# A change to a kernel

A Trainium2 kernel in raw Bass. Each change is traced through the code before it is run; then its result is given, and at the end why.

## The inputs

From the reference program:

~~~python
kernel_name = 'mk_dlrm_tower_d1_rec_r8_011a5e'
~~~

The reference program's inputs, by name, type and shape:

~~~text
r_dense_output: float32 [2048, 128]
ids: int32 [2048, 26]
tbl_0: float32 [1000, 128]
tbl_1: float32 [1250, 128]
tbl_2: float32 [12500, 128]
tbl_3: float32 [1250, 128]
tbl_4: float32 [125000, 128]
tbl_5: float32 [1250, 128]
tbl_6: float32 [12500, 128]
tbl_7: float32 [1000, 128]
tbl_8: float32 [1000, 128]
tbl_9: float32 [1250, 128]
tbl_10: float32 [1000, 128]
tbl_11: float32 [12500, 128]
tbl_12: float32 [1250, 128]
tbl_13: float32 [12500, 128]
tbl_14: float32 [1000, 128]
tbl_15: float32 [1250, 128]
tbl_16: float32 [12500, 128]
tbl_17: float32 [1000, 128]
tbl_18: float32 [1000, 128]
tbl_19: float32 [1000, 128]
tbl_20: float32 [12500, 128]
tbl_21: float32 [1250, 128]
tbl_22: float32 [1000, 128]
tbl_23: float32 [1000, 128]
tbl_24: float32 [1250, 128]
tbl_25: float32 [1000, 128]
W_top1: float32 [607, 512]
b_top1: float32 [512]
W_top2: float32 [512, 256]
b_top2: float32 [256]
W_top3: float32 [256, 1]
~~~

## The kernel

This version passes the check below.

~~~python
from contextlib import ExitStack
import concourse.bass as bass
from concourse import mybir
F32 = mybir.dt.float32
F32R = mybir.dt.float32r
U32 = mybir.dt.uint32
F16 = mybir.dt.float16
I32 = mybir.dt.int32
ALU = mybir.AluOpType
ACT = mybir.ActivationFunctionType
P = 128
D = 128
TABLE_ROWS = [1000, 1250, 12500, 1250, 125000, 1250, 12500, 1000, 1000, 1250, 1000, 12500, 1250,
              12500, 1000, 1250, 12500, 1000, 1000, 1000, 12500, 1250, 1000, 1000, 1250, 1000]
SELECTED = [0, 7, 8, 10, 14, 17, 18]
FETCHED = [f for f in range(len(TABLE_ROWS)) if f not in SELECTED]
SLOTS = [0] + [1 + f for f in SELECTED] + [1 + f for f in FETCHED]
F = len(SLOTS)
K_MAX = (F - 1) // 2
PAIRS = F * (F - 1) // 2
ZC = 3
ZK = PAIRS // ZC
SUB = 32
QUADS = P // SUB
GM = P - SUB + F
ROWS = 1000
CHUNKS = 8
CR = ROWS // CHUNKS
PARTS = 2
LEADING = 0xFFFFF000
STAGES = 4
RING = 3
NS = len(SELECTED)
NF = len(FETCHED)
S0 = 1 + NS
GROUP_SIZES = [4, 4, 4, 4, 2, 1]
GROUPS = [(S0 + sum(GROUP_SIZES[:g]), S0 + sum(GROUP_SIZES[:g + 1])) for g in range(len(GROUP_SIZES))]
NG = len(GROUPS)
assert GROUPS[-1][1] == F
GRAMS = 4
GB = SUB // GRAMS
TURNS = NG + 1
SKIPPED = 2
BANKS = 2
def group_turn(i, u, g):
    if isinstance(i, int) and i == 0:
        return SKIPPED + u * NG + g
    return i * (2 * TURNS) + (u * TURNS + (g + 1 if g else 0))
def pairs_turn(i, u, last=False):
    return i * (2 * TURNS) + (2 * TURNS + u if last else (u + 2) * TURNS + 1)
def turn_bank(u, g, first):
    return group_turn(0, u, g) % BANKS if first else (u * TURNS + (g + 1 if g else 0)) % BANKS
def pairs_bank(u, last):
    return pairs_turn(0, u, last) % BANKS
def pair_rows():
    first = {}
    n = D
    for a in range(F):
        for b in range(a + 1, F):
            first[a, b] = n
            n += 1
    rows = []
    for k in range(1, K_MAX + 1):
        for f in range(F):
            a, b = SLOTS[f], SLOTS[(f + k) % F]
            rows.append(first[min(a, b), max(a, b)])
    return rows
def tower(nc, dense_t, ids_fetched, ids_selected, tables, w1_pairs, w1_dense, w2, w3, b1, b2, out):
    B = dense_t.shape[1]
    H1 = w1_dense.shape[2]
    H2 = w2.shape[1]
    C1 = H1 // P
    N = 2 * P
    NP = B // N
    ROW = CHUNKS * D
    assert (C1, GRAMS, NG, NS) == (4, 4, 6, 7)
    with ExitStack() as ctx:
        def sb(name, shape, dt):
            return ctx.enter_context(nc.sbuf_tensor(name, shape, dt))
        def psum(name, shape):
            return ctx.enter_context(nc.psum_tensor(name, shape, F32))
        def sem(name):
            return ctx.enter_context(nc.semaphore(name))
        ident = sb("ident", [P, P], F32)
        row_i = sb("row_i", [CR, 1], I32)
        row_id = sb("row_id", [CR, 1], F32)
        w1z = sb("w1z", [ZK, ZC, H1], F32)
        w1ab = sb("w1ab", [P, 2, H1], F32)
        w1d = sb("w1d", [P, H1], F32)
        w2s = sb("w2s", [P, C1, H2], F32)
        b1s = sb("b1s", [P, C1], F32)
        w3s = sb("w3s", [P, H2], F32)
        b2s = sb("b2s", [P, H2], F32)
        parts = sb("parts", [CR, NS, PARTS, ROW], F32R)
        idx = sb("idx", [P, 2, NF], I32)
        rows = sb("rows", [P, 2, NF, D], F32)
        ids_b = sb("ids_b", [CR, NS, N], I32)
        ids_s = sb("ids_s", [CR, NS, N], F16)
        onehot = sb("onehot", [CR, RING, CHUNKS, N], F32R)
        staged = sb("staged", [P, S0, N], F32)
        feat = sb("feat", [P, 2, P, SUB], F32)
        gram = sb("gram", [P, 2, F, SUB], F32)
        z = sb("z", [P, 2, F + K_MAX, SUB], F32)
        pairs = sb("pairs", [P, 2, K_MAX, F], F32)
        zt = sb("zt", [P, ZC + 1, N], F32)
        h1 = sb("h1", [P, C1, N], F32)
        h2 = sb("h2", [P, 2, H2], F32)
        h2w = sb("h2w", [P, 2, H2], F32)
        y = sb("y", [P, B // P], F32)
        yt = sb("yt", [B // P, P], F32)
        staging = feat[0:CR, 1, :, :].rearrange("p s f -> p (s f)")
        tables_s = [staging[:, k * ROW:(k + 1) * ROW] for k in range(STAGES)]
        leading = [z[0:CR, :, :, :].rearrange("p u g f -> p (u g f)")[:, k * ROW:(k + 1) * ROW]
                   for k in range(2)]
        turn_ps = psum("turn_ps", [P, 2, 512])
        gram_ps = psum("gram_ps", [P, 2, GB * P])
        pick_ps = psum("pick_ps", [P, 512])[:, 0:N]
        mlp_ps = psum("mlp_ps", [P, 512])[:, 0:N]
        ids_in = [sem(f"ids_in{u}") for u in range(2)]
        rows_in = [[sem(f"rows_in{u}_{g}") for g in range(NG)] for u in range(2)]
        ids_b_in = sem("ids_b_in")
        staged_in = sem("staged_in")
        zt_in = sem("zt_in")
        table_in = [sem(f"table_in{o}") for o in range(NS)]
        w1z_in = sem("w1z_in")
        w1ab_in = sem("w1ab_in")
        mlp_in = sem("mlp_in")
        y_out = sem("y_out")
        pool_passed = sem("pool_passed")
        sp_passed = sem("sp_passed")
        ident_zero = sem("ident_zero")
        ident_done = sem("ident_done")
        row_i_done = sem("row_i_done")
        row_id_done = sem("row_id_done")
        feat_zero = sem("feat_zero")
        w1d_done = sem("w1d_done")
        leading_done = sem("leading_done")
        high_done = sem("high_done")
        low_done = sem("low_done")
        turned = sem("turned")
        turn_taken = sem("turn_taken")
        staged_taken = sem("staged_taken")
        ids_s_done = sem("ids_s_done")
        onehot_done = sem("onehot_done")
        picked = sem("picked")
        pick_taken = sem("pick_taken")
        grammed = sem("grammed")
        gram_taken = sem("gram_taken")
        z_done = sem("z_done")
        pairs_done = sem("pairs_done")
        hidden = sem("hidden")
        hidden_taken = sem("hidden_taken")
        second = sem("second")
        second_taken = sem("second_taken")
        scored = sem("scored")
        y_turned = sem("y_turned")
        yt_done = sem("yt_done")
        rows_free = TURNS * 2
        def columns(half):
            return slice(0, N) if half is None else slice(half * P, (half + 1) * P)
        block = ctx.enter_context(nc.Block())
        @block.sync
        def _(sp):
            def load_ids(i, u):
                sp.dma_start(idx[:, u, :], ids_fetched[bass.ds(i * N + u * P, P), :])\
                    .then_inc(ids_in[u], 16)
            def load_ids_b(i):
                sp.dma_start(ids_b[:, :, :], ids_selected[:, bass.ds(i * N, N)]
                             .rearrange("(a t) n -> a t n", a=1).to_broadcast([CR, NS, N]))\
                    .then_inc(ids_b_in, 16)
            def load_dense(i):
                sp.dma_start(staged[:, 0, :], dense_t[:, bass.ds(i * N, N)]).then_inc(staged_in, 16)
            def load_zt(i):
                sp.dma_start(zt[:, ZC, :], dense_t[:, bass.ds(i * N, N)]).then_inc(zt_in, 16)
            load_ids(0, 0)
            load_ids_b(0)
            def load_table(o):
                sp.dma_start(tables_s[o % STAGES], tables[SELECTED[o]].rearrange("(r c) d -> r (c d)", c=CHUNKS))\
                    .then_inc(table_in[o], 16)
            for o in range(STAGES):
                load_table(o)
                if o == 0:
                    load_ids(0, 1)
            load_dense(0)
            load_zt(0)
            for o in range(STAGES, NS):
                sp.wait_ge(low_done, o - STAGES + 1)
                load_table(o)
            sp.wait_ge(ids_s_done, 1)
            load_ids_b(1)
            sp.wait_ge(rows_in[0][NG // 2], 16 * (GROUPS[NG // 2][1] - GROUPS[NG // 2][0]))
            sp.dma_start(w1ab[:, :, :], w1_dense.rearrange("a k n -> k a n")).then_inc(w1ab_in, 16)
            sp.dma_start(w1z[:, :, :], w1_pairs.rearrange("(c k) n -> k c n", c=ZC)).then_inc(w1z_in, 16)
            sp.dma_start(w2s[:, :, :], w2.rearrange("(c k) n -> k c n", c=C1)).then_inc(mlp_in, 16)
            sp.dma_start(w3s[:, :], w3.to_broadcast([P, H2])).then_inc(mlp_in, 16)
            sp.dma_start(b1s[:, :], b1).then_inc(mlp_in, 16)
            sp.dma_start(b2s[:, :], b2.to_broadcast([P, H2])).then_inc(mlp_in, 16)
            last_group = 16 * (GROUPS[-1][1] - GROUPS[-1][0])
            def next_ids(i, u):
                sp.wait_ge(rows_in[u][NG - 1], i * last_group + last_group)
                sp.sem_inc(sp_passed, 1)
                load_ids(i + 1, u)
            def next_dense(i):
                sp.wait_ge(staged_taken, i * 2 + 2)
                sp.sem_inc(sp_passed, 1)
                load_dense(i + 1)
            def next_ids_b(i):
                sp.wait_ge(ids_s_done, i + 2)
                sp.sem_inc(sp_passed, 1)
                load_ids_b(i + 2)
            def pair(i):
                next_ids(i, 0)
                next_dense(i)
                next_ids(i, 1)
                sp.wait_ge(hidden, i * C1)
                sp.sem_inc(sp_passed, 1)
                load_zt(i)
            next_ids(0, 0)
            next_dense(0)
            next_ids(0, 1)
            next_ids_b(0)
            with sp.Fori(1, NP - 2) as i:
                pair(i)
                next_ids_b(i)
            pair(NP - 2)
            sp.wait_ge(hidden, (NP - 1) * C1)
            load_zt(NP - 1)
            sp.wait_ge(yt_done, 1)
            sp.dma_start(out.rearrange("(t p) a -> t (p a)", p=P), yt[:, :]).then_inc(y_out, 16)
            sp.wait_ge(y_out, 16)
        @block.gpsimd
        def _(pool):
            pool.memset(ident[:, :], 0.0).then_inc(ident_zero, 1)
            pool.wait_ge(ident_zero, 1)
            pool.affine_select(out=ident[:, :], in_=ident[:, :], compare_op=ALU.not_equal, fill=1.0,
                               base=0, pattern=[[-1, P]], channel_multiplier=1).then_inc(ident_done, 1)
            pool.iota(row_i[:, :], pattern=[[0, 1]], base=0, channel_multiplier=CHUNKS)\
                .then_inc(row_i_done, 1)
            with pool.Fori(0, NP) as i:
                for u in range(2):
                    pool.wait_ge(ids_in[u], i * 16 + 16)
                    pool.sem_inc(pool_passed, 1)
                    for g, (a, b) in enumerate(GROUPS):
                        pool.wait_ge(turned, i * (2 * TURNS) + (u * TURNS + g + SKIPPED + 1))
                        pool.sem_inc(pool_passed, 1)
                        for s in range(a, b):
                            n = s - S0
                            pool.indirect_dma_start(
                                rows[:, u, n, :], None, tables[FETCHED[n]],
                                bass.IndirectOffsetOnAxis(ap=idx[:, u, n:n + 1], axis=0))\
                                .then_inc(rows_in[u][g], 16)
        @block.tensor
        def _(pe):
            def turn_rows(i, u, g, first=False):
                a, b = GROUPS[g]
                bank = turn_bank(u, g, first)
                pe.wait_ge(rows_in[u][g], i * (16 * (b - a)) + 16 * (b - a))
                pe.wait_ge(turn_taken, group_turn(i, u, g) + 1)
                for s in range(a, b):
                    t = pe.transpose(turn_ps[:, bank, (s - a) * P:(s - a + 1) * P],
                                     rows[:, u, s - S0, :], ident[:, :])
                t.then_inc(turned, 1)
            def gram_blocks(i, u, c):
                if c == 0:
                    pe.wait_ge(turn_taken, group_turn(i, u, NG - 1) + (BANKS + 1))
                    pe.wait_ge(staged_taken, i * 2 + (u + 1))
                pe.wait_ge(gram_taken, i * (2 * GRAMS) + (u * GRAMS + c + 1))
                for k in range(GB):
                    j = c * GB + k
                    m = pe.matmul(gram_ps[0:GM, c % 2, k * P:k * P + QUADS * F]
                                  .rearrange("p (s g) -> p s g", s=QUADS),
                                  feat[:, u, j * QUADS:(j + 1) * QUADS, :].rearrange("d s f -> d (s f)")[:, 0:GM],
                                  feat[:, u, j * QUADS:(j + 1) * QUADS, 0:F],
                                  start=True, stop=True)
                m.then_inc(grammed, 1)
            def turn_pairs(i, u, last=False):
                pe.wait_ge(pairs_done, i * 2 + (u + 1))
                pe.wait_ge(turn_taken, pairs_turn(i, u, last) + 1)
                flat = pairs[:, u, :, :].rearrange("p k f -> p (k f)")
                for c in range(ZC):
                    t = pe.transpose(turn_ps[0:ZK, pairs_bank(u, last), c * P:(c + 1) * P],
                                     flat[:, c * ZK:(c + 1) * ZK], ident[:, :])
                t.then_inc(turned, 1)
            def pick(i, o):
                pe.wait_ge(onehot_done, i * NS + (o + 1))
                pe.wait_ge(pick_taken, i * NS + (o + 1))
                for c in range(CHUNKS):
                    for q in range(PARTS):
                        m = pe.matmul(pick_ps, parts[:, o, q, c * D:(c + 1) * D],
                                      onehot[:, o % RING, c, :], start=(c == 0 and q == 0),
                                      stop=(c == CHUNKS - 1 and q == PARTS - 1))
                m.then_inc(picked, 1)
            def layer1(i, n, ps=mlp_ps, half=None, last=False):
                x = columns(half)
                if n == 0:
                    pe.wait_ge(turn_taken, pairs_turn(i, 0 if half == 0 else 1, last) + (BANKS + 1))
                    pe.wait_ge(zt_in, i * 16 + 16)
                for c in range(ZC):
                    pe.matmul(ps[:, x], w1z[:, c, n * P:(n + 1) * P], zt[0:ZK, c, x],
                              start=(c == 0), stop=False)
                pe.matmul(ps[:, x], w1d[:, n * P:(n + 1) * P], zt[:, ZC, x],
                          start=False, stop=True).then_inc(hidden, 1)
            def layer1_in_turn(i, n):
                if n == 0:
                    pe.wait_ge(second_taken, i * 2 + 1)
                else:
                    pe.wait_ge(hidden_taken, i * C1 + n)
                layer1(i, n)
            def layer2(i, u, ps=mlp_ps):
                for c in range(C1):
                    m = pe.matmul(ps, h1[:, c, u * P:(u + 1) * P], w2s[:, c, :],
                                  start=(c == 0), stop=(c == C1 - 1))
                m.then_inc(second, 1)
            def layer2_in_turn(i, u):
                if u == 0:
                    pe.wait_ge(hidden_taken, i * C1 + C1)
                else:
                    pe.wait_ge(second_taken, i * 2 + 2)
                layer2(i, u)
            pe.sem_inc(turned, rows_free + SKIPPED)
            pe.wait_ge(ident_done, 1)
            for o in range(NS):
                if o < NG:
                    turn_rows(0, 0, o, first=True)
                pe.wait_ge(high_done, o + 1)
                pe.wait_ge(low_done, o + 1)
                pick(0, o)
            def pair(i, first=False):
                gram_blocks(i, 0, 0)
                turn_rows(i, 1, 0, first)
                gram_blocks(i, 0, 1)
                if not first:
                    turn_pairs(i - 1, 1)
                turn_rows(i, 1, 1, first)
                gram_blocks(i, 0, 2)
                if not first:
                    layer1_in_turn(i - 1, 0)
                turn_rows(i, 1, 2, first)
                gram_blocks(i, 0, 3)
                if not first:
                    layer1_in_turn(i - 1, 1)
                turn_rows(i, 1, 3, first)
                pick(i + 1, 0)
                if not first:
                    layer1_in_turn(i - 1, 2)
                turn_rows(i, 1, 4, first)
                pick(i + 1, 1)
                turn_rows(i, 1, 5, first)
                if not first:
                    layer1_in_turn(i - 1, 3)
                gram_blocks(i, 1, 0)
                pick(i + 1, 2)
                turn_rows(i + 1, 0, 0)
                gram_blocks(i, 1, 1)
                turn_pairs(i, 0)
                pick(i + 1, 3)
                turn_rows(i + 1, 0, 1)
                gram_blocks(i, 1, 2)
                pick(i + 1, 4)
                if not first:
                    layer2_in_turn(i - 1, 0)
                turn_rows(i + 1, 0, 2)
                gram_blocks(i, 1, 3)
                turn_rows(i + 1, 0, 3)
                pick(i + 1, 5)
                turn_rows(i + 1, 0, 4)
                pick(i + 1, 6)
                turn_rows(i + 1, 0, 5)
                if not first:
                    layer2_in_turn(i - 1, 1)
            pair(0, first=True)
            pe.wait_ge(w1z_in, 16)
            pe.wait_ge(w1d_done, 1)
            pe.wait_ge(mlp_in, 64)
            with pe.Fori(1, NP - 1) as i:
                pair(i)
            i = NP - 1
            gram_blocks(i, 0, 0)
            turn_rows(i, 1, 0)
            gram_blocks(i, 0, 1)
            turn_pairs(i - 1, 1)
            turn_rows(i, 1, 1)
            gram_blocks(i, 0, 2)
            pe.wait_ge(second_taken, (i - 1) * 2 + 1)
            layer1(i - 1, 0)
            turn_rows(i, 1, 2)
            gram_blocks(i, 0, 3)
            pe.wait_ge(pick_taken, NP * NS + 1)
            layer1(i - 1, 1, ps=pick_ps)
            turn_rows(i, 1, 3)
            pe.wait_ge(hidden_taken, (i - 1) * C1 + 1)
            layer1(i - 1, 2)
            turn_rows(i, 1, 4)
            pe.wait_ge(hidden_taken, (i - 1) * C1 + 2)
            layer1(i - 1, 3, ps=pick_ps)
            pe.wait_ge(hidden_taken, (i - 1) * C1 + C1)
            layer2(i - 1, 0)
            layer2(i - 1, 1, ps=pick_ps)
            turn_rows(i, 1, 5)
            gram_blocks(i, 1, 0)
            gram_blocks(i, 1, 1)
            turn_pairs(i, 0, last=True)
            gram_blocks(i, 1, 2)
            gram_blocks(i, 1, 3)
            pe.wait_ge(second_taken, i * 2)
            layer1(i, 0, half=0, last=True)
            pe.wait_ge(second_taken, i * 2 + 1)
            layer1(i, 1, ps=pick_ps, half=0)
            pe.wait_ge(hidden_taken, i * C1 + 1)
            layer1(i, 2, half=0)
            pe.wait_ge(hidden_taken, i * C1 + 2)
            layer1(i, 3, ps=pick_ps, half=0)
            turn_pairs(i, 1, last=True)
            pe.wait_ge(hidden_taken, i * C1 + C1)
            layer2(i, 0)
            layer1(i, 0, ps=pick_ps, half=1, last=True)
            pe.wait_ge(second_taken, i * 2 + 2)
            layer1(i, 1, half=1)
            pe.wait_ge(hidden_taken, (i + 1) * C1 + 1)
            layer1(i, 2, ps=pick_ps, half=1)
            pe.wait_ge(hidden_taken, (i + 1) * C1 + 2)
            layer1(i, 3, half=1)
            pe.wait_ge(hidden_taken, (i + 1) * C1 + C1)
            layer2(i, 1, ps=pick_ps)
            pe.wait_ge(scored, NP * 2)
            pe.transpose(mlp_ps[0:B // P, 0:P], y[:, :], ident[:, :]).then_inc(y_turned, 1)
        @block.vector
        def _(dve):
            def convert_ids(i):
                dve.wait_ge(ids_b_in, i * 16 + 16)
                dve.tensor_scalar(ids_s[:, :, :], ids_b[:, :, :], row_id[:, 0:1], None, ALU.subtract)\
                    .then_inc(ids_s_done, 1)
            def make_onehot(i, o, first=False):
                dve.wait_ge(ids_s_done, i + 1)
                if o >= RING:
                    dve.wait_ge(picked, i * NS + (o - RING + 1))
                elif not first:
                    before = max(k for k in range(NS) if k % RING == o)
                    dve.wait_ge(picked, i * NS - (NS - before - 1))
                for c in range(CHUNKS):
                    t = dve.tensor_scalar(onehot[:, o % RING, c, :], ids_s[:, o, :], float(c),
                                          None, ALU.is_equal)
                t.then_inc(onehot_done, 1)
            def make_parts(o):
                dve.wait_ge(table_in[o], 16)
                if o >= 2:
                    dve.wait_ge(high_done, o - 1)
                dve.tensor_scalar(leading[o % 2].bitcast(U32), tables_s[o % STAGES].bitcast(U32),
                                  LEADING, None, ALU.bitwise_and).then_inc(leading_done, 1)
                make_onehot(0, o, first=True)
                dve.wait_ge(leading_done, o + 1)
                dve.tensor_tensor(parts[:, o, 1, :], tables_s[o % STAGES], leading[o % 2], ALU.subtract)\
                    .then_inc(low_done, 1)
            def place_staged(i, u):
                dve.wait_ge(pick_taken, i * NS + (NS + 1))
                dve.wait_ge(staged_in, i * 16 + 16)
                dve.tensor_copy(feat[:, u, :, 0:S0].rearrange("d p s -> d s p"),
                                staged[:, :, u * P:(u + 1) * P]).then_inc(staged_taken, 1)
            def place_rows(i, u, g, first=False):
                a, b = GROUPS[g]
                dve.wait_ge(turned, group_turn(i, u, g) + (rows_free + 1))
                dve.tensor_copy(feat[:, u, :, a:b].rearrange("d p s -> d s p"),
                                turn_ps[:, turn_bank(u, g, first), 0:(b - a) * P]
                                .rearrange("d (s p) -> d s p", p=P)).then_inc(turn_taken, 1)
            def make_z(i, u):
                dve.wait_ge(gram_taken, i * (2 * GRAMS) + ((u + 1) * GRAMS + 2))
                dve.transpose(z[:, u, 0:F, :], gram[:, u, :, :])
                dve.transpose(z[:, u, F:F + K_MAX, :], gram[:, u, 0:K_MAX, :]).then_inc(z_done, 1)
                dve.wait_ge(z_done, i * 2 + (u + 3))
                flat = z[:, u, :, :].rearrange("p g f -> p (g f)")
                diagonals = bass.AP(flat.tensor, flat.offset + SUB,
                                    [list(flat.ap[0]), [SUB, K_MAX], [SUB + 1, F]])
                dve.tensor_copy(pairs[:, u, :, :], diagonals).then_inc(pairs_done, 1)
            def place_pairs(i, u, last=False):
                dve.wait_ge(turned, pairs_turn(i, u, last) + (rows_free + 1))
                dve.tensor_copy(zt[0:ZK, 0:ZC, u * P:(u + 1) * P].rearrange("k c (j s) -> k c s j", s=QUADS),
                                turn_ps[0:ZK, pairs_bank(u, last), 0:ZC * P]
                                .rearrange("k (c s j) -> k c s j", c=ZC, s=QUADS))\
                    .then_inc(turn_taken, 1)
            dve.sem_inc(turn_taken, BANKS + SKIPPED)
            for u in range(2):
                dve.memset(gram[:, u, :, :], 0.0).then_inc(z_done, 1)
            dve.memset(feat[:, 0, :, F:SUB], 0.0).then_inc(feat_zero, 1)
            dve.wait_ge(row_i_done, 1)
            dve.tensor_copy(row_id[:, :], row_i[:, :]).then_inc(row_id_done, 1)
            dve.wait_ge(row_id_done, 1)
            convert_ids(0)
            for o in range(NS):
                make_parts(o)
                if 1 <= o <= NG:
                    place_rows(0, 0, o - 1, first=True)
            place_staged(0, 0)
            dve.memset(feat[:, 1, :, F:SUB], 0.0).then_inc(feat_zero, 1)
            def score(i, u, ps=mlp_ps):
                dve.wait_ge(second, i * 2 + (u + 1))
                dve.tensor_tensor(h2[:, u, :], ps, b2s[:, :], ALU.add).then_inc(second_taken, 1)
                dve.wait_ge(second_taken, i * 2 + (u + 2))
                dve.scalar_tensor_tensor(h2w[:, u, :], h2[:, u, :], 0.0, w3s[:, :], ALU.max, ALU.mult,
                                         accum_out=y[:, bass.ds(i * 2 + u, 1)]).then_inc(scored, 1)
            def pair(i, first=False):
                place_staged(i, 1)
                convert_ids(i + 1)
                place_rows(i, 1, 0, first)
                make_onehot(i + 1, 0)
                if not first:
                    place_pairs(i - 1, 1)
                place_rows(i, 1, 1, first)
                make_onehot(i + 1, 1)
                place_rows(i, 1, 2, first)
                make_onehot(i + 1, 2)
                place_rows(i, 1, 3, first)
                make_z(i, 0)
                place_rows(i, 1, 4, first)
                place_rows(i, 1, 5, first)
                make_onehot(i + 1, 3)
                if first:
                    dve.wait_ge(w1ab_in, 16)
                    dve.tensor_tensor(w1d[:, :], w1ab[:, 0, :], w1ab[:, 1, :], ALU.add).then_inc(w1d_done, 1)
                place_rows(i + 1, 0, 0)
                make_onehot(i + 1, 4)
                place_pairs(i, 0)
                place_rows(i + 1, 0, 1)
                make_onehot(i + 1, 5)
                place_rows(i + 1, 0, 2)
                if not first:
                    score(i - 1, 0)
                make_onehot(i + 1, 6)
                place_rows(i + 1, 0, 3)
                place_rows(i + 1, 0, 4)
                place_rows(i + 1, 0, 5)
                place_staged(i + 1, 0)
                make_z(i, 1)
                if not first:
                    score(i - 1, 1)
            dve.sem_inc(second_taken, 1)
            pair(0, first=True)
            dve.wait_ge(mlp_in, 64)
            with dve.Fori(1, NP - 1) as i:
                pair(i)
            i = NP - 1
            place_staged(i, 1)
            place_rows(i, 1, 0)
            place_pairs(i - 1, 1)
            for g in range(1, 4):
                place_rows(i, 1, g)
            make_z(i, 0)
            place_rows(i, 1, 4)
            score(i - 1, 0)
            score(i - 1, 1, ps=pick_ps)
            place_rows(i, 1, 5)
            place_pairs(i, 0, last=True)
            make_z(i, 1)
            place_pairs(i, 1, last=True)
            score(i, 0)
            score(i, 1, ps=pick_ps)
            dve.wait_ge(y_turned, 1)
            dve.tensor_copy(yt[:, :], mlp_ps[0:B // P, 0:P]).then_inc(yt_done, 1)
        @block.scalar
        def _(act):
            def keep_grams(i, u, c):
                if c == 0:
                    act.wait_ge(z_done, i * 2 + (u + 1))
                act.wait_ge(grammed, i * (2 * GRAMS) + (u * GRAMS + c + 1))
                blocks = gram_ps[:, c % 2, :].rearrange("p (j x) -> p j x", j=GB)
                for s in range(QUADS):
                    q = slice(s * SUB, s * SUB + F)
                    t = act.activation(gram[q, u, :, c * GB:(c + 1) * GB].rearrange("p g j -> p j g"),
                                       blocks[q, :, s * F:(s + 1) * F], ACT.Copy)
                t.then_inc(gram_taken, 1)
            def keep_pick(i, o):
                act.wait_ge(picked, i * NS + (o + 1))
                act.activation(staged[:, 1 + o, :], pick_ps, ACT.Copy).then_inc(pick_taken, 1)
            def keep_hidden(i, n, ps=mlp_ps, half=None):
                x = columns(half)
                act.wait_ge(hidden, i * C1 + (n + 1 + (C1 if half == 1 else 0)))
                act.activation(h1[:, n, x], ps[:, x], ACT.Relu, bias=b1s[:, n:n + 1]).then_inc(hidden_taken, 1)
            act.sem_inc(gram_taken, 2)
            act.sem_inc(pick_taken, 1)
            for o in range(NS):
                act.wait_ge(leading_done, o + 1)
                act.activation(parts[:, o, 0, :], leading[o % 2], ACT.Copy).then_inc(high_done, 1)
                if o > 0:
                    keep_pick(0, o - 1)
            keep_pick(0, NS - 1)
            def pair(i, first=False):
                keep_grams(i, 0, 0)
                keep_grams(i, 0, 1)
                keep_grams(i, 0, 2)
                if not first:
                    keep_hidden(i - 1, 0)
                keep_grams(i, 0, 3)
                if not first:
                    keep_hidden(i - 1, 1)
                act.wait_ge(staged_taken, i * 2 + 2)
                keep_pick(i + 1, 0)
                if not first:
                    keep_hidden(i - 1, 2)
                keep_pick(i + 1, 1)
                if not first:
                    keep_hidden(i - 1, 3)
                keep_grams(i, 1, 0)
                keep_pick(i + 1, 2)
                keep_grams(i, 1, 1)
                keep_pick(i + 1, 3)
                keep_grams(i, 1, 2)
                keep_pick(i + 1, 4)
                keep_grams(i, 1, 3)
                keep_pick(i + 1, 5)
                keep_pick(i + 1, 6)
            pair(0, first=True)
            act.wait_ge(mlp_in, 64)
            with act.Fori(1, NP - 1) as i:
                pair(i)
            i = NP - 1
            keep_grams(i, 0, 0)
            keep_grams(i, 0, 1)
            keep_grams(i, 0, 2)
            keep_hidden(i - 1, 0)
            keep_grams(i, 0, 3)
            keep_hidden(i - 1, 1, ps=pick_ps)
            keep_hidden(i - 1, 2)
            keep_hidden(i - 1, 3, ps=pick_ps)
            for c in range(GRAMS):
                keep_grams(i, 1, c)
            for half in range(2):
                for n in range(C1):
                    keep_hidden(i, n, ps=pick_ps if (n + half) % 2 else mlp_ps, half=half)
def kernel(**inputs):
    import numpy as np
    import concourse.bacc as bacc
    from concourse.bass_utils import run_bass_kernel_spmd as run
    a = {k: np.asarray(v) for k, v in inputs.items()}
    ids, w1 = a["ids"], a["W_top1"]
    arrays = {
        "dense_t": a["r_dense_output"].T,
        "ids_fetched": ids[:, FETCHED],
        "ids_selected": ids[:, SELECTED].T,
        "w1_pairs": w1[pair_rows()],
        "w1_dense": np.stack([w1[:D], w1[D + PAIRS:]]),
        "w2": a["W_top2"],
        "w3": a["W_top3"].reshape(1, -1),
        "b1": a["b_top1"].reshape(-1, P).T,
        "b2": a["b_top2"].reshape(1, -1),
    }
    arrays |= {f"tbl_{f}": a[f"tbl_{f}"] for f in range(len(TABLE_ROWS))}
    arrays = {k: np.ascontiguousarray(v) for k, v in arrays.items()}
    nc = bacc.Bacc("TRN2", target_bir_lowering=False, num_devices=1)
    ap = {k: nc.dram_tensor(k, v.shape, mybir.dt.from_np(v.dtype), kind="ExternalInput").ap()
          for k, v in arrays.items()}
    out = nc.dram_tensor("y_out_dram", (ids.shape[0], 1), F32, kind="ExternalOutput").ap()
    tower(nc, ap["dense_t"], ap["ids_fetched"], ap["ids_selected"],
          [ap[f"tbl_{f}"] for f in range(len(TABLE_ROWS))], ap["w1_pairs"], ap["w1_dense"],
          ap["w2"], ap["w3"], ap["b1"], ap["b2"], out)
    return run(nc, [arrays], core_ids=[0]).results[0]["y_out_dram"]
~~~

## The check

Each version is built for the chip and then run in the instruction-level simulator with its race detector on. The run must end, and the outputs must be finite and agree with the reference within bounds. A version can fail by a data race, a semaphore race, a deadlock, NaN or inf, wrong values, a read of memory that it has not written, or a refusal by the build. The simulator fills memory that was never written with NaN and refuses most reads of bytes that still belong to an earlier tile. The race detector takes semaphore waits and drains, with what follows from them, as order. Queue order serves between TensorE's matmuls and transposes, except in the row-tile case below; on another engine it does not order a compute instruction's write after an earlier compute instruction's read, whatever the distance. It also counts as data races, when nothing orders them, two engines on one PSUM bank and 32-partition quadrant, reads included; two matmuls from different row tiles of one tiling mode into one bank and quadrant; and two Pool instructions in which different Q7 cores both read or both write the same 16 partitions, the cores being counted from each operand's start partition. A wait on an engine's compute instruction covers its earlier compute instructions. Most reads of SBUF or PSUM bytes last written under another tensor's name are refused, padding included.

## Change 1, to the kernel above

~~~diff
--- before.py
+++ after.py
@@ -15,6 +15,7 @@
 SELECTED = [0, 7, 8, 10, 14, 17, 18]
 FETCHED = [f for f in range(len(TABLE_ROWS)) if f not in SELECTED]
 SLOTS = [0] + [1 + f for f in SELECTED] + [1 + f for f in FETCHED]
+LATE = SELECTED[5:]
 F = len(SLOTS)
 K_MAX = (F - 1) // 2
 PAIRS = F * (F - 1) // 2
@@ -31,6 +32,8 @@
 STAGES = 4
 RING = 3
 NS = len(SELECTED)
+NL = len(LATE)
+NE = NS - NL
 NF = len(FETCHED)
 S0 = 1 + NS
 GROUP_SIZES = [4, 4, 4, 4, 2, 1]
@@ -73,7 +76,7 @@
     N = 2 * P
     NP = B // N
     ROW = CHUNKS * D
-    assert (C1, GRAMS, NG, NS) == (4, 4, 6, 7)
+    assert (C1, GRAMS, NG, NS, NL) == (4, 4, 6, 7, 2)
     with ExitStack() as ctx:
         def sb(name, shape, dt):
             return ctx.enter_context(nc.sbuf_tensor(name, shape, dt))
@@ -92,7 +95,8 @@
         w3s = sb("w3s", [P, H2], F32)
         b2s = sb("b2s", [P, H2], F32)
         parts = sb("parts", [CR, NS, PARTS, ROW], F32R)
-        idx = sb("idx", [P, 2, NF], I32)
+        idx = sb("idx", [P, 2, NF + NL], I32)
+        late_rows = sb("late_rows", [P, 2, NL, D], F32)
         rows = sb("rows", [P, 2, NF, D], F32)
         ids_b = sb("ids_b", [CR, NS, N], I32)
         ids_s = sb("ids_s", [CR, NS, N], F16)
@@ -112,12 +116,15 @@
         tables_s = [staging[:, k * ROW:(k + 1) * ROW] for k in range(STAGES)]
         leading = [z[0:CR, :, :, :].rearrange("p u g f -> p (u g f)")[:, k * ROW:(k + 1) * ROW]
                    for k in range(2)]
+        late_table = h1[0:CR, :, :].rearrange("p c n -> p (c n)")
+        late_leading = sb("late_leading", [CR, ROW], F32)[:, :]
         turn_ps = psum("turn_ps", [P, 2, 512])
         gram_ps = psum("gram_ps", [P, 2, GB * P])
         pick_ps = psum("pick_ps", [P, 512])[:, 0:N]
         mlp_ps = psum("mlp_ps", [P, 512])[:, 0:N]
         ids_in = [sem(f"ids_in{u}") for u in range(2)]
         rows_in = [[sem(f"rows_in{u}_{g}") for g in range(NG)] for u in range(2)]
+        late_in = [sem(f"late_in{u}") for u in range(2)]
         ids_b_in = sem("ids_b_in")
         staged_in = sem("staged_in")
         zt_in = sem("zt_in")
@@ -137,6 +144,8 @@
         leading_done = sem("leading_done")
         high_done = sem("high_done")
         low_done = sem("low_done")
+        late_turned = sem("late_turned")
+        late_taken = sem("late_taken")
         turned = sem("turned")
         turn_taken = sem("turn_taken")
         staged_taken = sem("staged_taken")
@@ -175,7 +184,7 @@
             load_ids(0, 0)
             load_ids_b(0)
             def load_table(o):
-                sp.dma_start(tables_s[o % STAGES], tables[SELECTED[o]].rearrange("(r c) d -> r (c d)", c=CHUNKS))\
+                sp.dma_start(tables_s[o % STAGES] if o < NE else late_table, tables[SELECTED[o]].rearrange("(r c) d -> r (c d)", c=CHUNKS))\
                     .then_inc(table_in[o], 16)
             for o in range(STAGES):
                 load_table(o)
@@ -183,9 +192,10 @@
                     load_ids(0, 1)
             load_dense(0)
             load_zt(0)
-            for o in range(STAGES, NS):
+            for o in range(STAGES, NE):
                 sp.wait_ge(low_done, o - STAGES + 1)
                 load_table(o)
+            load_table(NE)
             sp.wait_ge(ids_s_done, 1)
             load_ids_b(1)
             sp.wait_ge(rows_in[0][NG // 2], 16 * (GROUPS[NG // 2][1] - GROUPS[NG // 2][0]))
@@ -218,6 +228,9 @@
             next_ids(0, 0)
             next_dense(0)
             next_ids(0, 1)
+            for o in range(NE + 1, NS):
+                sp.wait_ge(low_done, o)
+                load_table(o)
             next_ids_b(0)
             with sp.Fori(1, NP - 2) as i:
                 pair(i)
@@ -236,19 +249,28 @@
                                base=0, pattern=[[-1, P]], channel_multiplier=1).then_inc(ident_done, 1)
             pool.iota(row_i[:, :], pattern=[[0, 1]], base=0, channel_multiplier=CHUNKS)\
                 .then_inc(row_i_done, 1)
-            with pool.Fori(0, NP) as i:
-                for u in range(2):
-                    pool.wait_ge(ids_in[u], i * 16 + 16)
+            def fetch(to, u, n, table, landed):
+                pool.indirect_dma_start(to, None, tables[table],
+                                        bass.IndirectOffsetOnAxis(ap=idx[:, u, n:n + 1], axis=0))\
+                    .then_inc(landed, 16)
+            def fetch_tile(i, u, first=False):
+                pool.wait_ge(ids_in[u], i * 16 + 16)
+                if not first:
                     pool.sem_inc(pool_passed, 1)
-                    for g, (a, b) in enumerate(GROUPS):
+                for g, (a, b) in enumerate(GROUPS):
+                    if not first:
                         pool.wait_ge(turned, i * (2 * TURNS) + (u * TURNS + g + SKIPPED + 1))
                         pool.sem_inc(pool_passed, 1)
-                        for s in range(a, b):
-                            n = s - S0
-                            pool.indirect_dma_start(
-                                rows[:, u, n, :], None, tables[FETCHED[n]],
-                                bass.IndirectOffsetOnAxis(ap=idx[:, u, n:n + 1], axis=0))\
-                                .then_inc(rows_in[u][g], 16)
+                    for s in range(a, b):
+                        fetch(rows[:, u, s - S0, :], u, s - S0, FETCHED[s - S0], rows_in[u][g])
+                    if first and g == NG // 2:
+                        for n in range(NL):
+                            fetch(late_rows[:, u, n, :], u, NF + n, LATE[n], late_in[u])
+            for u in range(2):
+                fetch_tile(0, u, first=True)
+            with pool.Fori(1, NP) as i:
+                for u in range(2):
+                    fetch_tile(i, u)
         @block.tensor
         def _(pe):
             def turn_rows(i, u, g, first=False):
@@ -317,14 +339,27 @@
                 else:
                     pe.wait_ge(second_taken, i * 2 + 2)
                 layer2(i, u)
+            def turn_late(u):
+                pe.wait_ge(late_in[u], 16 * NL)
+                if u > 0:
+                    pe.wait_ge(late_taken, u)
+                for n in range(NL):
+                    t = pe.transpose(mlp_ps[:, n * P:(n + 1) * P], late_rows[:, u, n, :], ident[:, :])
+                t.then_inc(late_turned, 1)
+            def wait_parts(o):
+                pe.wait_ge(high_done, o + 1)
+                pe.wait_ge(low_done, o + 1)
             pe.sem_inc(turned, rows_free + SKIPPED)
             pe.wait_ge(ident_done, 1)
-            for o in range(NS):
-                if o < NG:
-                    turn_rows(0, 0, o, first=True)
-                pe.wait_ge(high_done, o + 1)
-                pe.wait_ge(low_done, o + 1)
+            for o in range(NE):
+                turn_rows(0, 0, o, first=True)
+                if o == NG - 2:
+                    turn_late(0)
+                wait_parts(o)
                 pick(0, o)
+            pe.sem_inc(picked, NL)
+            for g in range(NE, NG):
+                turn_rows(0, 0, g, first=True)
             def pair(i, first=False):
                 gram_blocks(i, 0, 0)
                 turn_rows(i, 1, 0, first)
@@ -340,6 +375,8 @@
                 if not first:
                     layer1_in_turn(i - 1, 1)
                 turn_rows(i, 1, 3, first)
+                if first:
+                    turn_late(1)
                 pick(i + 1, 0)
                 if not first:
                     layer1_in_turn(i - 1, 2)
@@ -361,9 +398,13 @@
                     layer2_in_turn(i - 1, 0)
                 turn_rows(i + 1, 0, 2)
                 gram_blocks(i, 1, 3)
+                if first:
+                    wait_parts(5)
+                pick(i + 1, 5)
                 turn_rows(i + 1, 0, 3)
-                pick(i + 1, 5)
                 turn_rows(i + 1, 0, 4)
+                if first:
+                    wait_parts(6)
                 pick(i + 1, 6)
                 turn_rows(i + 1, 0, 5)
                 if not first:
@@ -441,19 +482,22 @@
                     t = dve.tensor_scalar(onehot[:, o % RING, c, :], ids_s[:, o, :], float(c),
                                           None, ALU.is_equal)
                 t.then_inc(onehot_done, 1)
-            def make_parts(o):
+            def cut_leading(o, table, to):
                 dve.wait_ge(table_in[o], 16)
-                if o >= 2:
-                    dve.wait_ge(high_done, o - 1)
-                dve.tensor_scalar(leading[o % 2].bitcast(U32), tables_s[o % STAGES].bitcast(U32),
-                                  LEADING, None, ALU.bitwise_and).then_inc(leading_done, 1)
-                make_onehot(0, o, first=True)
+                dve.tensor_scalar(to.bitcast(U32), table.bitcast(U32), LEADING, None, ALU.bitwise_and)\
+                    .then_inc(leading_done, 1)
+            def make_low(o, table, cut):
                 dve.wait_ge(leading_done, o + 1)
-                dve.tensor_tensor(parts[:, o, 1, :], tables_s[o % STAGES], leading[o % 2], ALU.subtract)\
-                    .then_inc(low_done, 1)
-            def place_staged(i, u):
+                dve.tensor_tensor(parts[:, o, 1, :], table, cut, ALU.subtract).then_inc(low_done, 1)
+            def place_late(u):
+                dve.wait_ge(late_turned, u + 1)
+                dve.tensor_copy(staged[:, 1 + NE:S0, u * P:(u + 1) * P],
+                                mlp_ps[:, 0:NL * P].rearrange("d (s p) -> d s p", p=P)).then_inc(late_taken, 1)
+            def place_staged(i, u, first=False):
                 dve.wait_ge(pick_taken, i * NS + (NS + 1))
                 dve.wait_ge(staged_in, i * 16 + 16)
+                if first:
+                    dve.wait_ge(late_taken, u + 1)
                 dve.tensor_copy(feat[:, u, :, 0:S0].rearrange("d p s -> d s p"),
                                 staged[:, :, u * P:(u + 1) * P]).then_inc(staged_taken, 1)
             def place_rows(i, u, g, first=False):
@@ -485,11 +529,20 @@
             dve.tensor_copy(row_id[:, :], row_i[:, :]).then_inc(row_id_done, 1)
             dve.wait_ge(row_id_done, 1)
             convert_ids(0)
-            for o in range(NS):
-                make_parts(o)
-                if 1 <= o <= NG:
+            for o in range(NE):
+                if o >= 2:
+                    dve.wait_ge(high_done, o - 1)
+                cut_leading(o, tables_s[o % STAGES], leading[o % 2])
+                make_onehot(0, o, first=True)
+                make_low(o, tables_s[o % STAGES], leading[o % 2])
+                if o > 0:
                     place_rows(0, 0, o - 1, first=True)
-            place_staged(0, 0)
+            dve.sem_inc(onehot_done, NL)
+            place_rows(0, 0, NE - 1, first=True)
+            place_late(0)
+            for g in range(NE, NG):
+                place_rows(0, 0, g, first=True)
+            place_staged(0, 0, first=True)
             dve.memset(feat[:, 1, :, F:SUB], 0.0).then_inc(feat_zero, 1)
             def score(i, u, ps=mlp_ps):
                 dve.wait_ge(second, i * 2 + (u + 1))
@@ -498,17 +551,20 @@
                 dve.scalar_tensor_tensor(h2w[:, u, :], h2[:, u, :], 0.0, w3s[:, :], ALU.max, ALU.mult,
                                          accum_out=y[:, bass.ds(i * 2 + u, 1)]).then_inc(scored, 1)
             def pair(i, first=False):
-                place_staged(i, 1)
-                convert_ids(i + 1)
                 place_rows(i, 1, 0, first)
-                make_onehot(i + 1, 0)
-                if not first:
+                if not first:
+                    place_staged(i, 1)
                     place_pairs(i - 1, 1)
                 place_rows(i, 1, 1, first)
+                convert_ids(i + 1)
+                make_onehot(i + 1, 0)
+                place_rows(i, 1, 2, first)
                 make_onehot(i + 1, 1)
-                place_rows(i, 1, 2, first)
+                place_rows(i, 1, 3, first)
                 make_onehot(i + 1, 2)
-                place_rows(i, 1, 3, first)
+                if first:
+                    place_late(1)
+                    place_staged(i, 1, first)
                 make_z(i, 0)
                 place_rows(i, 1, 4, first)
                 place_rows(i, 1, 5, first)
@@ -521,10 +577,18 @@
                 place_pairs(i, 0)
                 place_rows(i + 1, 0, 1)
                 make_onehot(i + 1, 5)
+                if first:
+                    cut_leading(5, late_table, late_leading)
                 place_rows(i + 1, 0, 2)
+                if first:
+                    make_low(5, late_table, late_leading)
                 if not first:
                     score(i - 1, 0)
                 make_onehot(i + 1, 6)
+                if first:
+                    dve.wait_ge(high_done, 6)
+                    cut_leading(6, late_table, late_leading)
+                    make_low(6, late_table, late_leading)
                 place_rows(i + 1, 0, 3)
                 place_rows(i + 1, 0, 4)
                 place_rows(i + 1, 0, 5)
@@ -574,14 +638,17 @@
                 x = columns(half)
                 act.wait_ge(hidden, i * C1 + (n + 1 + (C1 if half == 1 else 0)))
                 act.activation(h1[:, n, x], ps[:, x], ACT.Relu, bias=b1s[:, n:n + 1]).then_inc(hidden_taken, 1)
+            def make_high(o, cut):
+                act.wait_ge(leading_done, o + 1)
+                act.activation(parts[:, o, 0, :], cut, ACT.Copy).then_inc(high_done, 1)
             act.sem_inc(gram_taken, 2)
             act.sem_inc(pick_taken, 1)
-            for o in range(NS):
-                act.wait_ge(leading_done, o + 1)
-                act.activation(parts[:, o, 0, :], leading[o % 2], ACT.Copy).then_inc(high_done, 1)
+            for o in range(NE):
+                make_high(o, leading[o % 2])
                 if o > 0:
                     keep_pick(0, o - 1)
-            keep_pick(0, NS - 1)
+            keep_pick(0, NE - 1)
+            act.sem_inc(pick_taken, NL)
             def pair(i, first=False):
                 keep_grams(i, 0, 0)
                 keep_grams(i, 0, 1)
@@ -604,7 +671,11 @@
                 keep_pick(i + 1, 3)
                 keep_grams(i, 1, 2)
                 keep_pick(i + 1, 4)
+                if first:
+                    make_high(5, late_leading)
                 keep_grams(i, 1, 3)
+                if first:
+                    make_high(6, late_leading)
                 keep_pick(i + 1, 5)
                 keep_pick(i + 1, 6)
             pair(0, first=True)
@@ -633,7 +704,7 @@
     ids, w1 = a["ids"], a["W_top1"]
     arrays = {
         "dense_t": a["r_dense_output"].T,
-        "ids_fetched": ids[:, FETCHED],
+        "ids_fetched": ids[:, FETCHED + LATE],
         "ids_selected": ids[:, SELECTED].T,
         "w1_pairs": w1[pair_rows()],
         "w1_dense": np.stack([w1[:D], w1[D + PAIRS:]]),
~~~

### Trace

**1. Hunks in order.**
- `LATE = [17, 18]`, `NL = 2`, `NE = 5`; the assert is widened.
- `idx` has 21 columns; new `late_rows`, `late_leading`; `late_table` is a view of `h1`.
- New semaphores `late_in`, `late_turned`, `late_taken`.
- SP: tables 5 and 6 load into `late_table`; table 6 follows `next_ids(0, 1)`.
- Pool: trip 0 is peeled, without `turned` waits and `pool_passed` increments; late gathers follow group 3.
- PE: `turn_late` transposes into `mlp_ps`; five prologue picks; `picked += 2`; `wait_parts(5)`, `wait_parts(6)`; `pick(i + 1, 5)` moves before `turn_rows(i + 1, 0, 3)`.
- DVE: `make_parts` is split; `place_late`; `onehot_done += 2`; the head of `pair` is reordered; late cuts.
- ACT: `make_high`; `pick_taken += 2`; late highs.
- Host: the ids gain two columns.

**2. Shapes, space, legality.** `h1` flattens to 4 × 256 = 1024 = `ROW`. `turn_late` fills 2 × 128 columns of `mlp_ps`. `staged[:, 6:8, ...]` is [128, 2, 128], as is its source. `late_table` keeps the tensor name `h1`. Growth is 2048 + 4096 + 16 = 6160 bytes per partition. H1 = 512; H2 = 256 since `layer2` writes `mlp_ps`. KiB: `parts` 56, `onehot` 24, `feat` 32, `rows` 19, `z` 10, `w1z` 6, `gram` 6.75, `ids_b` 7, `ids_s` 3.5, `staged` 8, `w1ab` 4, `w1d` 2, `w2s` 4, `zt` 4, `h1` 4, `h2` and `h2w` 4, `pairs` 2.74, `w3s` and `b2s` 2, the rest about 1.3. That is about 200.3, and 206.3 after. In bytes: 57344 + 24576 + 32768 + 19456 + 10240 + 6144 + 6912 + 7168 + 3584 + 8192 + 4096 + 2048 + 4096 + 4096 + 4096 + 4096 + 2808 + 2048 = 203768. Add `ident` 512, `yt` 512, `idx` 168, `b1s` 16, row ids 8, and 6144 new: 211128, plus `y` at 4·B/128 bytes, with B = 2048. The Trainium skill, SBUF — State Buffer, gives about 208 KiB (212992) usable. About 1.8 KiB remains for `y` and padding, so it fits narrowly.

**3. Removed Pool waits.** For trip 0 they needed `turned` ≥ 3 to 15 against an opening value of 16. No data order leaves with them.

**4. Bare increments.** PE `sem_inc(picked, 2)` follows `pick(0, 4)`. The Trainium skill, PSUM — Partial Sum Buffer, states that a sequencer-only increment waits only for earlier instructions to be dispatched, not completed. Can the +2 overtake `pick(0, 4)`'s increment? `picked` stands at 4 before that pick completes. `keep_pick(0, 4)` waits `picked` ≥ 5. PE passed `pick_taken` ≥ 5 before `pick(0, 4)`, which shows picks 0 to 3 complete. No wait or drain stands between the last matmul and `pe.sem_inc(picked, NL)`. The +2 can lift 4 to 6 while the matmul group runs, and the ACT wait for 5 is met by either increment. ACT then reads `pick_ps` while PE writes it. This is a wait that different increments can meet.

**5. The other two bare increments.** DVE `sem_inc(onehot_done, NL)` comes after `make_low(4)`, whose wait `leading_done` ≥ 5 covers the cut, which precedes `make_onehot(0, 4)`. `place_rows(0, 0, 3)` waits on PE's `turn_rows(0, 0, 3)`, which follows only `pick(0, 2)`. Nothing shows DVE that `make_onehot(0, 4)` is complete, and `pick(0, 4)` waits `onehot_done` ≥ 5: likely the same ambiguity, though PE's `low_done` ≥ 5 covers the data. ACT `sem_inc(pick_taken, NL)` follows `keep_pick(0, 4)` directly: the values run 5, 6, 8, or 5, 7, 8. Its waiters need 8 (`place_staged(0, 0)`, `pick(1, 0)`), which takes both increments, so that one is sound. For `onehot_done` the unordered orders are 4, 5, 7 or 4, 6, 7. DVE's increment precedes PE's in time, since `pick(0, 4)` needs `low_done` ≥ 5.

**6. Prologue progress.** PE order: rows 0, pick 0, ..., rows 4, `turn_late(0)`, pick 4, rows 5. `turn_rows(0, 0, g)` needs `turn_taken` ≥ 3 + g from an opening 4. So g = 4 needs three placements, done in DVE trips o = 1 to 3. `late_in[0]` = 32 depends on Pool only. DVE: `place_rows(0, 0, 4)`, `place_late(0)`, `place_rows(0, 0, 5)`, `place_staged` at `pick_taken` 8. SP's `load_table(4)` waits `low_done` ≥ 1. No cycle appears.

**7. `pair(0)` progress.** `turn_late(1)` follows `turn_rows(0, 1, 3)` and needs `late_taken` ≥ 1. DVE `convert_ids(1)` needs `load_ids_b(1)`, issued after `ids_s_done` ≥ 1. `make_onehot(1, 0)` needs `picked` ≥ 7, `(1, 1)` ≥ 5, `(1, 2)` ≥ 6, all met. `place_staged(0, 1)` releases ACT's `staged_taken` ≥ 2 and SP's `next_dense(0)`. SP next needs `rows_in[1][5]`, then `low_done` ≥ 6 for table 6. `cut_leading(5)` follows `make_onehot(1, 5)` (`picked` ≥ 10). ACT `make_high(5)` follows `keep_pick(1, 4)`; PE issues `pick(1, 4)` needing `onehot_done` ≥ 12, available earlier. `make_onehot(1, 6)` needs `picked` ≥ 11. ACT's `make_high(6)` stands before `keep_pick(1, 5)` and needs cut 6, which needs `high_done` ≥ 6 and table 6. PE's `pick(1, 5)` needs `pick_taken` ≥ 13, from `keep_pick(1, 4)`. `turn_rows(1, 0, 3)` needs `place_rows(1, 0, 1)`, done. `turn_rows(1, 0, 4)` needs `(1, 0, 2)`, done. All of these resolve.

**8. Late buffers.** Table 6 overwrites `late_table` after `low_done` ≥ 6, which covers both DVE reads. Cut 6 rewrites `late_leading` after ACT's read (`high_done` ≥ 6). The earlier DVE read by `make_low(5)` is covered through `table_in[6]`, whose DMA was issued after `low_done` ≥ 6. `h1` is rewritten by `keep_hidden(0, 0)` after `layer1`, which follows `wait_parts(6)` on PE. `mlp_ps`: `layer1(0, 0)` follows PE waits on `turn_taken` from DVE instructions later than `place_late(1)`, which covers it.

**9. Staging inside `feat[:, 1]`.** `place_rows(0, 1, 0)` now opens `pair(0)` and writes over staging bytes. `place_staged(0, 0)` waited `late_taken` ≥ 1, a DVE completion later than all `make_low` reads of staging, so those reads are ordered.

**10. Steady state, briefly.** `convert_ids(i + 1)` rewrites `ids_s` after `make_onehot(i, 6)`. The `z_done` self-wait in `make_z(i - 1, 1)` covers it. For i = 0 the `late_taken` wait covers it. `place_rows(i, 1, 0)` now precedes `place_staged(i, 1)`. `feat[:, 1]` was read by grams of i − 1, covered by the `gram_taken` wait in `make_z(i - 1, 1)`. `keep_pick(i + 1, 0)` still waits `staged_taken`.

**11. Weighing.** No deadlock was found, and the space fits narrowly. The first fault is in the prologue: `sem_inc(onehot_done, NL)` and `sem_inc(picked, NL)` are unordered against the engine increments that the waits at 5 expect. The opening `sem_inc` lines of the passing code precede any engine increment, so they have no such rival. A PSUM race on `pick_ps` follows only from the ambiguous wait. The forecast is a semaphore race.

Verdict before the run: it fails with a semaphore race (chance of passing: 17 in 100).

### Result

The version failed with a semaphore race.

~~~text
SemaphoreRace: Activation (I-2073) waits for semaphore $148 picked >= 5, which can be met by PE (I-611) (incremented it to 5) and also by PE (I-612) (incremented it to 7): on hardware the wait may pass after either.
~~~

## Trying a fix

Step 4 found this: `picked` reaches 5 through `pick(0, 4)` (I-611) and 7 through `pe.sem_inc(picked, NL)` (I-612), with `keep_pick(0, 4)` (I-2073) waiting for 5. Step 5 names the bare increment on `onehot_done`. Each bare increment must follow its engine's fifth count.

~~~diff
--- before.py
+++ after.py
@@ -358,4 +358,5 @@
                 wait_parts(o)
                 pick(0, o)
+            pe.wait_ge(picked, NE)
             pe.sem_inc(picked, NL)
             for g in range(NE, NG):
@@ -538,4 +539,5 @@
                 if o > 0:
                     place_rows(0, 0, o - 1, first=True)
+            dve.wait_ge(onehot_done, NE)
             dve.sem_inc(onehot_done, NL)
             place_rows(0, 0, NE - 1, first=True)
~~~

Each +2 is now ordered after the five increments that a wait for 5 counts, so it cannot meet that wait early. Both new waits look back at earlier work of their own engine, and close no cycle. `pick_taken` needs no such wait: its next waiters ask for 8 and count both increments. Counts and space stay the same. The remaining risk is a later fault in the late-table code that the first stop hid; a recount found none. Chance of passing: 84 in 100.

The patched version passed the check.

The run shows that with both waits in place the reported race is gone and the check finds no other fault; by the rule for waits it is the one on `picked` that closes the reported race. The patched version was not run on a chip. It cures the fault and keeps the whole change. PE now holds `turn_rows(0, 0, 5)` until `pick(0, 4)` completes. No run tested the `onehot_done` hunk alone. "Each bare increment must follow" is too wide: `act.sem_inc(pick_taken, NL)` passed without such a wait.

## Why change 1 failed

One ground comes from the Trainium skill, PSUM — Partial Sum Buffer: with no covering wait or drain between them, a sequencer's own increment is no completion signal for engine work before it; so here the wait for 5 can be met by either increment, as the message says. The original kernel's bare increments come before any engine increment of their semaphore, so they had no rival. A run on a chip could go wrong: ScalarE could read `pick_ps` while TensorE writes that bank, which the same page gives as a PSUM collision error with wrong data.

The trace in hindsight. Step 4 decided it, with the wait for 5 and the two increments that the message names. Its 6 is the count when the +2 comes first, and the message's 7 is the count when it comes second. Step 5's "the same ambiguity" does not hold: the +2 on `onehot_done` is ordered after neither PE's wait for 5 nor `make_onehot(0, 4)`, but PE has passed `low_done` ≥ 5 by then, so the five counts that its wait asks for are already in. The data are safe there, since `low_done` ≥ 5 shows that instruction complete before PE's wait begins; whether this increment alone would fail the check was not run. Step 5's last sentence is false: `low_done` ≥ 5 shows `make_low(4)` complete, but DVE's bare increment comes after `make_low(4)` and `place_rows(0, 0, 3)`, so nothing orders it before PE's. The `pick_taken` case, judged sound, passed unchanged in the patched version. On step 2, the build accepted the space. Step 6's "depends on Pool only" leaves out SP: Pool waits for `ids_in[0]`, which SP's `load_ids(0, 0)` raises. That load waits for nothing, so the step's conclusion stands.

To carry over. When a bare `sem_inc` adds to a semaphore after engine instructions that increment it, check every wait that does not count the addition but whose threshold the addition could help reach. The addition is safe for such a wait when it is ordered after that wait, or after the increments that the wait counts; a wait by the issuing engine just before the addition is one way to get the second.
